# A change to a kernel

A Trainium2 kernel in raw Bass. Each change is traced through the code before it is run; then its result is given, and at the end why.

## The inputs

The reference program's inputs, by name, type and shape:

~~~text
x: float32 [2, 256, 128]
ctx_1024: float32 [2, 512, 128]
mask_BxS2_ff1: float32 [2, 512]
mask_SxS2_bk0: bool [256, 512]
mask_BxS2_ik1: int32 [2, 512]
L0_xattn_w_q: float32 [16, 128, 64]
L0_xattn_w_k: float32 [16, 128, 64]
L0_xattn_w_v: float32 [16, 128, 64]
L0_xattn_w_o: float32 [1024, 128]
L0_xattn_b_o: float32 [128]
L0_ffn_tile_sigs: float32 [8, 128]
L0_ffn_W: float32 [8, 128, 128]
L0_ffn_b: float32 [8, 128]
L1_xattn_Wq: float32 [128, 128]
L1_xattn_Wk: float32 [128, 128]
L1_xattn_Wv: float32 [128, 128]
L1_xattn_Wo: float32 [128, 128]
L1_ffn_Wq: float32 [128, 128]
L1_ffn_bq: float32 [128]
L1_ffn_Wk: float32 [128, 128]
L1_ffn_bk: float32 [128]
L1_ffn_Wv: float32 [128, 128]
L1_ffn_bv: float32 [128]
L1_ffn_Wo: float32 [128, 128]
L1_ffn_bo: float32 [128]
L1_ffn_ln1_g: float32 [128]
L1_ffn_ln1_b: float32 [128]
L1_ffn_ln2_g: float32 [128]
L1_ffn_ln2_b: float32 [128]
L1_ffn_gate_w: float32 [128, 8]
L1_ffn_gate_b: float32 [8]
L1_ffn_W1: float32 [8, 128, 512]
L1_ffn_b1: float32 [8, 512]
L1_ffn_W2: float32 [8, 512, 128]
L1_ffn_b2: float32 [8, 128]
L2_xattn_ln_gamma: float32 [128]
L2_xattn_ln_beta: float32 [128]
L2_xattn_w_q: float32 [128, 1024]
L2_xattn_w_kv: float32 [128, 2048]
L2_xattn_w_out: float32 [1024, 128]
L2_xattn_b_out: float32 [128]
L2_xattn_gate: float32 [1]
L2_ffn_weight: float32 [128, 128]
L2_ffn_bias: float32 [128]
L2_ffn_delta_w: float32 [128, 4]
L2_ffn_delta_act: float32 [1]
L3_xattn_Wq: float32 [128, 128]
L3_xattn_bq: float32 [128]
L3_xattn_Wk: float32 [128, 128]
L3_xattn_bk: float32 [128]
L3_xattn_Wv: float32 [128, 128]
L3_xattn_bv: float32 [128]
L3_ffn_attention_mask: float32 [4, 1, 512, 512]
L3_ffn_position_ids: int32 [4, 512]
L3_ffn_router_w: float32 [128, 1]
L3_ffn_router_b: float32 [1]
L3_ffn_wq: float32 [128, 128]
L3_ffn_wk: float32 [128, 128]
L3_ffn_wv: float32 [128, 128]
L3_ffn_wo: float32 [128, 128]
L3_ffn_w1: float32 [128, 512]
L3_ffn_w2: float32 [512, 128]
L3_ffn_ln1: float32 [128]
L3_ffn_ln2: float32 [128]
~~~

## The kernel

This version passes the check below. Parts that the changes do not touch are left out, as marked.

~~~python
from contextlib import ExitStack
import concourse.bass as bass
from concourse import mybir
F32 = mybir.dt.float32
F16 = mybir.dt.float16
BF16 = mybir.dt.bfloat16
I32 = mybir.dt.int32
U8 = mybir.dt.uint8
ALU = mybir.AluOpType
ACT = mybir.ActivationFunctionType
AX = mybir.AxisListType
P = 128
B, S, D = 2, 256, 128
SK = 512
NT = B * S // P
# ... lines 16 to 18 left out
H = 16
DH = 64
DN = 8
INNER = H * DH
NPAIR = INNER // P
E = 8
# ... lines 25 to 29 left out
BIG = 3.0e38
PARTS = ((0, 0), (1, 0), (0, 1))
# ... lines 32 to 37 stand in the diff
UPH = B * 2
UPI = HPI * UPH
# ... lines 40 to 70 left out
def build(nc, A, out, upto=8):
    with ExitStack() as ctx:
        def sb(name, shape, dt=F32):
            return ctx.enter_context(nc.sbuf_tensor(name, shape, dt))
        named = {}
        def sem(name):
            if name not in named:
                named[name] = ctx.enter_context(nc.semaphore(name.replace(".", "_")))
            return named[name]
        bank = {b: ctx.enter_context(nc.psum_tensor(f"ps{b}", [P, 512], F32))
                for b in ["S0", "S1", "S2", "S3", "T0", "T1", "O", "M"]}
        full = {b: sem(f"full_{b}") for b in bank}
# ... lines 83 to 85 left out
        def take(pe, name, b, times=1):
            at[name] = (b, fills[b])
            if fills[b]:
                pe.wait_ge(free[b], fills[b])
            fills[b] += times
            return bank[b]
        def filled(eng, name, n=0):
            b, k = at[name]
            eng.wait_ge(full[b], k + 1 + n)
            return bank[b]
        def emptied(eng, name, n=0):
            b, k = at[name]
            eng.wait_ge(free[b], k + 1 + n)
        def full_of(name):
            return full[at[name][0]]
        def free_of(name):
            return free[at[name][0]]
        X = sb("X", [P, NT, D])
        ident = sb("ident", [P, P])
# ... lines 105 to 112 left out
        before = sb("before", [P, E, E])
# ... lines 114 to 116 left out
        Amat = sb("Amat", [P, H, D])
        V = sb("V", [P, NC, INNER])
        O = sb("Oall", [P, NT, INNER])
# ... lines 120 to 124 left out
        HT = [O[:, 2 * k:2 * k + 2, :].rearrange("p a c -> p (a c)").rearrange("p (k t) -> p k t", k=NF)
              for k in range(2)]
# ... lines 127 to 135 stand in the diff
        PT = [sb(f"PT{k}", [P, SK]) for k in range(4)]
        PTH = [PT[k][:].bitcast(F16)[:, 0:SK] for k in range(4)]
# ... lines 138 to 154 left out
        XN = [sb(f"XN{k}", [P, NT, D]) for k in range(2)]
        XT = [sb(f"XT{k}", [P, TOK]) for k in range(2)]
        tmp = sb("tmp", [P, NT, D])
# ... lines 158 to 182 left out
        l3wo = sb("l3wo", [P, D])
        l3w1 = sb("l3w1", [P, F])
# ... lines 185 to 191 stand in the diff
        slot_f = sb("slot_f", [P, SLOTS])
        pick = sb("pick", [P, NT, GS])
# ... lines 194 to 219 stand in the diff
        h3 = sb("h3", [P, NF, GS])
        keep = sb("keep", [P, NT])
# ... lines 222 to 230 left out
        route_w = Amat[:, 0:E, :]
        OTN = PT[0][:]
        wrow = PT[0][:].rearrange("p (t j) -> p t j", t=NT)
# ... lines 234 to 241 stand in the diff
        rowp = {n: rows[:, ROW_AT[n], :] for n, _ in ROWS}
        colp = {n: cols[:, E * NF + k:E * NF + k + 1] for k, n in enumerate(COLS)}
# ... lines 244 to 249 left out
        def wide(t):
            return t.unsqueeze(1).broadcast_to([P, NT, D])
# ... lines 252 to 280 left out
        def pe_wide_values(pe, L, parts, banks="S0 S1 S2 S3"):
# ... lines 282 to 284 left out
            for n in parts:
                b = names[n % len(names)]
                ps = take(pe, f"{L}.V{n}", b)
                c, half = n // 2, n % 2
                pe.matmul(ps[:], ctxT[:, c * P:(c + 1) * P], bigw[:, 2, half * 512:(half + 1) * 512],
                          start=True, stop=True).then_inc(full[b], 1)
        def pe_attention(pe, a, KT, xT, last_v):
# ... lines 292 to 303 left out
            def reuse(name, k):
                b, base = at[name]
# ... lines 306 to 419 left out
            pe_tiles(pe, f"{name}.b", "O", lambda t: ohT[:, t * P:(t + 1) * P], lambda t: rows8[:], D)
# ... lines 421 to 428 left out
        def pe_l0f(pe):
# ... lines 430 to 440 left out
            for n in range(2 * NT):
                ps = take(pe, f"L0f.y{n}", f"S{n % 4}")
                half, t = n // NT, n % NT
# ... lines 444 to 463 left out
        def pe_l1f(pe):
# ... lines 465 to 484 left out
            def hidden(i, k2):
                par = k2 % 2
                pe.wait_ge(sem(f"ld.W1_{par}"), 16 * (i + k2 // 2 + 1))
                for k in range(NF):
                    b, base = at[f"moe.h{k}"]
                    pe.wait_ge(free[b], base + 2 * i + k2)
                    pe.matmul(bank[b][:], W1[par][:, k * P:(k + 1) * P], XT[0][:], start=True, stop=True)\
                        .then_inc(full[b], 1)
            def outputs(i, k2):
                b, base = at[f"moe.y{k2}"]
                pe.wait_ge(sem(f"ld.W2_{k2}"), 16 * (i + 1))
                pe.wait_ge(free[b], base + i)
# ... lines 497 to 502 left out
            def rounds(i, last):
                for k2 in range(2):
# ... lines 505 to 510 stand in the diff
                rounds(i, False)
            rounds(E // 2 - 1, True)
        def pe_l2x(pe):
            pe_wide_values(pe, "L2", range(6, 2 * NC))
            pe_ln(pe, "L2x", XN[1])
# ... lines 516 to 519 left out
        def pe_l2f(pe):
# ... lines 521 to 524 left out
            pe.transpose(ps[:, 0:P], sq[:, 9, :], ident[:]).then_inc(full["T0"], 1)
# ... lines 526 to 529 left out
        def pe_l3x(pe):
            pe_ln(pe, "L3x", XN[1])
            emptied(pe, "L3x.xt")
            pe_one(pe, "L3x.q", "M", sq[:, 10, :], XT[1][:])
            pe_attention(pe, L3X, KN, XT[1], ["L3x.v0", "L3x.v1"])
        def pe_l3f(pe):
# ... lines 536 to 543 stand in the diff
            pe_one(pe, "L3f.w", "M", rw_all[:], XT[0][:])
# ... lines 545 to 556 stand in the diff
                for q2 in range(2):
                    t2 = 2 * b + q2
                    for q1 in range(2):
# ... lines 560 to 570 stand in the diff
            pe.wait_ge(sem("ld.L3f"), 6 * 16)
# ... lines 572 to 577 stand in the diff
                mm = pe.transpose(ps[:, k * GS:(k + 1) * GS], ra[:, k * H:(k + 1) * H, :].rearrange("p h d -> p (h d)"),
# ... lines 579 to 605 stand in the diff
            pe.wait_ge(sem("L3f.hn"), 2)
            turned("L3f.x1T", hn[:])
            emptied(pe, "L3f.x1T")
            ps = take(pe, "L3f.h", "O")
            for k in range(NF):
                mm = pe.matmul(ps[:, k * GS:(k + 1) * GS], l3w1[:, k * P:(k + 1) * P], hnT[:], start=True, stop=True)
            mm.then_inc(full["O"], 1)
            emptied(pe, "L3f.h")
            ps = take(pe, "L3f.y", "O")
            for k in range(NF):
                mm = pe.matmul(ps[0:GS, 0:D], h3[:, k, :], l3w2[:, k, :], start=(k == 0), stop=(k == NF - 1))
            mm.then_inc(full["O"], 1)
# ... lines 618 to 620 left out
        def _(pe):
            pe.wait_ge(sem("ident"), 2)
# ... lines 623 to 652 left out
        def act_copy(act, name, dst, n=512):
            ps = filled(act, name)
            nc.scalar.copy(dst, ps[:, 0:n]).then_inc(free_of(name), 1)
        def act_high(act, name, dst, bias=None, scale=1.0):
            ps = filled(act, name)
            src = ps[:] if len(dst.shape) == 2 else ps[:].rearrange("p (k d) -> p k d", d=dst.shape[-1])
            if bias is None:
                ins = nc.scalar.mul(dst, src, scale)
            else:
                ins = nc.scalar.activation(dst, src, ACT.Identity, bias=bias)
# ... lines 663 to 676 left out
        def act_attention(act, a, last_mask=None):
# ... lines 678 to 686 left out
            def exps(i, j):
# ... lines 688 to 691 left out
                if not isinstance(i, int) or i * UPI + j >= 4:
                    b, base = at[f"{n}.T{j % 2}"]
# ... lines 694 to 701 left out
            def proj(h, hh):
                filled(act, f"{n}.proj", h)
                if not isinstance(h, int) or h >= 2:
                    b, base = at[f"{n}.S3"]
# ... lines 706 to 728 left out
        def act_moe(act):
# ... lines 730 to 732 left out
            def gelus(i, k2):
                for k in range(NF):
# ... lines 735 to 737 left out
                    nc.scalar.activation(HT[k2][:, k, :], ps[:], ACT.Gelu,
                                         bias=cols[:, bass.ds((2 * i + k2) * NF + k, 1)]).then_inc(free_of(f"moe.h{k}"), 1)
# ... lines 740 to 745 left out
        def _(act):
# ... lines 747 to 758 left out
            if upto >= 3:
                act_copy(act, "L1x.xt", XT[0][:])
                act_high(act, "L1x.q", q16[:, 0:TOK], scale=float(DN) ** -0.5)
# ... lines 762 to 764 left out
            if upto >= 4:
# ... lines 766 to 769 left out
                act_wide_prep(act, "L2")
# ... lines 771 to 776 stand in the diff
                act_copy(act, "L2x.xt", XT[1][:])
# ... lines 778 to 786 left out
            if upto >= 7:
                act_copy(act, "L3x.xt", XT[1][:])
# ... lines 789 to 798 stand in the diff
                    .then_inc(free_of("L3f.h"), 1)
        @block.vector
        def _(dve):
            chain = [0]
            def link(ins):
                chain[0] += 1
                ins.then_inc(sem("dve_chain"), 1)
                dve.wait_ge(sem("dve_chain"), chain[0])
            def ln(name, src, dst, meanwhile=()):
                for t in range(NT):
                    ins = dve.bn_stats(ln_st[:, t, :], src[:, t, :])
                link(ins)
                for t in range(NT):
                    ins = dve.bn_aggr(ln_mv[:, t, :], ln_st[:, t, :])
# ... lines 813 to 817 left out
                for t in range(NT):
                    dve.tensor_scalar(dst[:, t, :], src[:, t, :], ln_mv[:, t, 0:1], ln_rs[:, t:t + 1],
                                      ALU.subtract, ALU.mult).then_inc(sem(f"{name}.xn"), 1)
            def copy(name, dst, n=512):
                ps = filled(dve, name)
                dve.tensor_copy(dst, ps[:, 0:n]).then_inc(free_of(name), 1)
            def low(name, dst, high, bias=None, scale=None):
# ... lines 825 to 827 left out
                if bias is not None:
                    ins = dve.scalar_tensor_tensor(out=dst, in0=src, scalar=bias, in1=high, op0=ALU.add,
                                                   op1=ALU.subtract)
                elif scale is not None:
                    ins = dve.scalar_tensor_tensor(out=dst, in0=src, scalar=scale, in1=high, op0=ALU.mult,
                                                   op1=ALU.subtract)
                else:
                    ins = dve.tensor_tensor(dst, src, high, ALU.subtract)
                ins.then_inc(free_of(name), 1)
# ... lines 837 to 839 left out
            def wide_prep(L):
# ... lines 841 to 843 left out
                for g in range(1, 4, 2):
                    ps = filled(dve, f"{L}.A{g}")
                    dve.tensor_copy(Amat[:, heads(g), :], ps[:].rearrange("p (c d) -> p c d", c=4))\
                        .then_inc(free_of(f"{L}.A{g}"), 1)
# ... lines 848 to 852 left out
            def mask_prep():
                dve.wait_ge(sem("ld.mask_in"), 16)
                for q in range(2):
                    ins = dve.tensor_copy(tmp32[q], mask_in[:, q, :])
                link(ins)
                for q in range(2):
                    dve.tensor_reduce(any_key[:, q:q + 1], tmp32[q], AX.X, ALU.max)
                    ins = dve.tensor_scalar(mask_n[:, q, :], tmp32[q], 0.0, -1.0e9, ALU.is_equal, ALU.mult)
# ... lines 861 to 863 left out
            def attention(a, bias=None):
# ... lines 865 to 917 left out
                def norm(i, hh):
# ... lines 919 to 922 left out
                    dve.tensor_tensor(O[:, :, bass.ds(col, a.dv)],
                                      ps[:, 0:UPH * a.dv].rearrange("p (t v) -> p t v", t=UPH),
                                      rZ[:, hh % 2, :].unsqueeze(2).broadcast_to([P, UPH, a.dv]), ALU.mult)\
                        .then_inc(free["O"], 1)
# ... lines 927 to 962 left out
            def out_copies(a, chunks):
                for c in range(1, chunks, 2):
                    copy(f"{a.name}.oT{c}", OT[:, c, :])
            def add_out(name, bias):
                ps = filled(dve, name)
                link(dve.tensor_tensor(tmp[:], ps[:].rearrange("p (t d) -> p t d", t=NT), wide(bias), ALU.add))
                link(dve.tensor_tensor(X[:], X[:], tmp[:], ALU.add))
                dve.tensor_copy(small[:, 63:64], small[:, 62:63]).then_inc(free_of(name), 1)
            def choose(src, count):
# ... lines 972 to 982 stand in the diff
                    low(f"L1x.k{g}", KN[:, CTX + g * 512:CTX + (g + 1) * 512], KN[:, g * 512:(g + 1) * 512])
                else:
                    low(f"L1x.v{g}", VNL[:, 4 * g:4 * g + 4, :], VNH[:, 4 * g:4 * g + 4, :])
            def l0f():
                ln("L0f", X, XN[1], [lambda: l1x_low(0, "k"), lambda: l1x_low(1, "k")])
                for g in range(2):
                    l1x_low(g, "v")
                copy("vec", cols[:], NV)
                copy("L0f.sigT", signT[:], E)
# ... lines 992 to 994 left out
                dve.tensor_copy(small[:, 0:1], small[:, 62:63]).then_inc(sem("L0f.factors"), 1)
                done = [0] * NT
                for half in range(2):
                    for k in range(4):
                        for t in range(NT):
# ... lines 1000 to 1006 left out
                            ins = dve.scalar_tensor_tensor(out=X[:, t, :], in0=bank[f"S{t}"][:, k * P:(k + 1) * P],
                                                           scalar=oh8[:, t, 4 * half + k:4 * half + k + 1],
                                                           in1=X[:, t, :], op0=ALU.mult, op1=ALU.add)
                            if k < 3:
                                chain[0] += 1
                                done[t] = chain[0]
                                ins.then_inc(sem("dve_chain"), 1)
                            else:
                                ins.then_inc(free_of(f"L0f.y{n}"), 1)
# ... lines 1016 to 1019 left out
                dve.tensor_tensor(X[:], X[:], ps[:].rearrange("p (t d) -> p t d", t=NT), ALU.add)\
                    .then_inc(free_of("L0f.b"), 1)
                emptied(dve, "L0f.b")
            def copy_rows(name):
                ps = filled(dve, name)
                dve.tensor_copy(ohT[:], ps[0:E, :]).then_inc(free_of(name), 1)
            def l1x():
                ln("L1x", X, XN[0])
                low("L1x.q", q16[:, TOK:2 * TOK], q16[:, 0:TOK], scale=float(DN) ** -0.5)
                dve.tensor_copy(small[:, 0:1], small[:, 62:63]).then_inc(sem("L1x.keys"), 1)
# ... lines 1030 to 1032 left out
                dve.tensor_copy(small[:, 63:64], small[:, 62:63]).then_inc(free_of("L1x.y"), 1)
# ... lines 1034 to 1039 left out
            def l1f():
# ... lines 1041 to 1046 left out
                halves(q16[:, 0:TOK], q16[:, TOK:2 * TOK], Zt[:]).then_inc(free_of("L1f.q"), 1)
                low("L1f.k", KN[:, CTX:CTX + TOK], KN[:, 0:TOK], bias=colp["L1_ffn_bk"])
                ps = filled(dve, "L1f.v")
                link(dve.tensor_tensor(tmp[:], ps[:].rearrange("p (t d) -> p t d", t=NT),
                                       wide(rowp["L1_ffn_bv"]), ALU.add))
                halves(VNH[:, 0:NT, :], VNL[:, 0:NT, :], tmp[:]).then_inc(free_of("L1f.v"), 1)
                dve.tensor_copy(small[:, 0:1], small[:, 62:63]).then_inc(sem("L1f.keys"), 1)
                attention(L1F)
                ps = filled(dve, "L1f.y")
                dve.tensor_tensor(y_sb[:], ps[:].rearrange("p (t d) -> p t d", t=NT), wide(rowp["L1_ffn_bo"]),
                                  ALU.add).then_inc(free_of("L1f.y"), 1)
                emptied(dve, "L1f.y")
# ... lines 1059 to 1064 stand in the diff
                                  shortp["L1_ffn_gate_b"].unsqueeze(1).broadcast_to([P, NT, E]), ALU.add)\
                    .then_inc(free_of("L1f.gate"), 1)
                emptied(dve, "L1f.gate")
                link(dve.tensor_reduce(rank[:], sc8[:], AX.X, ALU.max))
                dve.tensor_tensor(sc8[:], sc8[:], rank[:].unsqueeze(2).broadcast_to([P, NT, E]), ALU.subtract)\
# ... lines 1070 to 1073 left out
                link(dve.tensor_reduce(rank[:], pr8[:], AX.X, ALU.add))
                link(dve.reciprocal(cnt[:], rank[:]))
# ... lines 1076 to 1081 stand in the diff
                emptied(dve, "moe.b")
                def add_up(i, k2):
# ... lines 1084 to 1088 left out
                    for t in range(NT):
                        ins = dve.scalar_tensor_tensor(out=acc[:, t, :], in0=ps[:, t * P:(t + 1) * P],
# ... lines 1091 to 1096 stand in the diff
                    add_up(i, 0)
                    add_up(i, 1)
# ... lines 1099 to 1101 left out
                link(scaled_add(acc, acc, "L1_ffn_ln2_g", "L1_ffn_ln2_b", XN[0]))
                link(dve.tensor_tensor(X[:], X[:], acc[:], ALU.add))
            def l2x():
                ln("L2a", X, y_sb, lows("L2", range(8, 10)))
# ... lines 1106 to 1108 left out
                scaled_add(XN[1], y_sb, "L2_xattn_ln_gamma", "L2_xattn_ln_beta", None).then_inc(sem("L2x.xn"), NT)
# ... lines 1110 to 1121 left out
                dve.tensor_copy(small[:, 63:64], small[:, 62:63]).then_inc(free_of("L2x.y"), 1)
# ... lines 1123 to 1127 left out
            def l3x_v(g):
# ... lines 1129 to 1132 left out
                halves(VNH[:, 4 * g:4 * g + 4, :], VNL[:, 4 * g:4 * g + 4, :], part[:])\
                    .then_inc(free_of(f"L3x.v{g}"), 1)
# ... lines 1135 to 1159 left out
            def l2f():
# ... lines 1161 to 1169 left out
                quantise(y_sb[:].rearrange("p t d -> p (t d)"), acc[:].rearrange("p t d -> p (t d)"), NT * NQ,
                         dlt[:, 4:5].broadcast_to([P, NT * NQ])).then_inc(sem("L2f.xn"), NT)
# ... lines 1172 to 1174 left out
            def l3x():
# ... lines 1176 to 1178 left out
                halves(Qst[0][:, 0:TOK], Qst[0][:, TOK:2 * TOK], Zt[:]).then_inc(free_of("L3x.q"), 1)
                emptied(dve, "L3x.q")
                dve.tensor_copy(small[:, 0:1], small[:, 62:63]).then_inc(sem("L3x.qst"), 1)
                dve.tensor_copy(small[:, 1:2], small[:, 62:63]).then_inc(sem("L3x.keys"), 1)
                attention(L3X, lambda j: row_b[:, (j // 2) * SK:(j // 2 + 1) * SK])
                emptied(dve, "L3x.O")
                link(dve.tensor_tensor(X[:], X[:], O[:, :, 0:D], ALU.add))
            def rms(src, gain, k):
                link(dve.tensor_tensor(hn[:], src, src, ALU.mult))
                link(dve.tensor_reduce(ss[:, 0:1], hn[:], AX.X, ALU.add))
                dve.tensor_scalar(ss[:, 1:2], ss[:, 0:1], 1.0 / D, 1e-6, ALU.mult, ALU.add)\
                    .then_inc(sem("L3f.ms"), 1)
# ... lines 1191 to 1204 stand in the diff
                emptied(dve, "L3f.w")
                link(dve.tensor_tensor(cmp1[:, :, 0:P], wrow, ident[:].unsqueeze(1).broadcast_to([P, NT, P]),
                                       ALU.mult))
                link(dve.tensor_reduce(wcol[:], cmp1[:, :, 0:P], AX.X, ALU.add))
                dve.tensor_copy(xw[:, :, D], wcol[:])
                dve.wait_ge(sem("consts"), 5)
                for t in range(NT):
# ... lines 1212 to 1225 stand in the diff
                                            ALU.is_equal)
# ... lines 1227 to 1306 stand in the diff
                dve.tensor_copy(o3T[:], ps[:, 0:GS]).then_inc(free_of("L3f.oT"), 1)
                ps = filled(dve, "L3f.o2")
                dve.tensor_tensor(x1[:], ps[0:GS, 0:D], xs[:, 0:D], ALU.add).then_inc(free_of("L3f.o2"), 1)
# ... lines 1310 to 1312 left out
                dve.tensor_copy(hnT[:], ps[:, 0:GS]).then_inc(free_of("L3f.x1T"), 1)
                ps = filled(dve, "L3f.y")
# ... lines 1315 to 1327 stand in the diff
            copy("ctxT1", ctxT[:, 512:1024])
            emptied(dve, "ctxT0")
# ... lines 1330 to 1355 left out
            dve.tensor_copy(small[:, 61:62], small[:, 62:63]).then_inc(sem("done"), 1)
        @block.gpsimd
        def _(pool):
# ... lines 1359 to 1361 left out
            def stage_A(a, L):
# ... lines 1363 to 1365 left out
                for h in range(2):
                    pool.tensor_copy(Ast[h][:], Amat[:, h, :]).then_inc(sem(f"{n}.ast"), 1)
# ... lines 1368 to 1399 left out
            pool.memset(ident[:], 0.0).then_inc(sem("ident"), 1)
            pool.wait_ge(sem("ident"), 1)
            pool.affine_select(out=ident[:], in_=ident[:], compare_op=ALU.not_equal, fill=1.0, base=0,
                               pattern=[[-1, P]], channel_multiplier=1).then_inc(sem("ident"), 1)
            pool.wait_ge(sem("half"), 1)
# ... lines 1405 to 1418 stand in the diff
            pool.iota(slot_i[:], [[1, SLOTS]], base=0, channel_multiplier=0).then_inc(sem("pconst"), 1)
            pool.wait_ge(sem("pconst"), 3)
            pool.tensor_copy(slot_f[:], slot_i[:]).then_inc(sem("pconst"), 1)
            pool.wait_ge(sem("pconst"), 4)
            pool.memset(slot_f[:, NSEL:SLOTS], -1.0).then_inc(sem("consts"), 1)
            pool.wait_ge(sem("consts"), 5)
            pool.memset(one[:], 1.0).then_inc(sem("consts"), 1)
            pool.memset(s_half[:], -0.5).then_inc(sem("pconst"), 1)
            pool.wait_ge(sem("pconst"), 5)
            pool.wait_ge(sem("consts"), 6)
# ... lines 1429 to 1453 left out
        def _(sp):
            tiles = "b (t p) d -> p (b t) d"
            sp.dma_start(X[:], A["x"].rearrange(tiles, p=P)).then_inc(sem("ld.x"), 16)
# ... lines 1457 to 1564 left out
~~~

## The check

Each version is built for the chip and then run in the instruction-level simulator with its race detector on. The run must end, and the outputs must be finite and agree with the reference within bounds. A version can fail by a data race, a semaphore race, a deadlock, NaN or inf, wrong values, a read of memory that it has not written, or a refusal by the build. The simulator fills memory that was never written with NaN and refuses most reads of bytes that still belong to an earlier tile.

## Change 1, to the kernel above

~~~diff
--- before.py
+++ after.py
@@ -32,6 +32,7 @@
 SLOTS = 32
 NSEL = int(0.125 * S) - 1
 GS = B * SLOTS
+NXW = D + 1 + DN
 PI = 3.141592653589793
 LN2 = 0.6931471805599453
 HPI = 2
@@ -127,9 +128,9 @@
         cmp1 = O[:, 0, :].rearrange("p (t j) -> p t j", t=NT)
         cmp2 = O[:, 1, :].rearrange("p (t j) -> p t j", t=NT)
         qm = O[:, 2, :].rearrange("p (h k) -> p h k", h=H)
-        s3 = O[0:GS, 3, :].rearrange("p (h k) -> p h k", h=H)
-        p3 = Amat[0:GS, 0:8, :].rearrange("p a c -> p (a c)").rearrange("p (h k) -> p h k", h=H)
-        p3T = Amat[0:GS, 8:16, :].rearrange("p a c -> p (a c)").rearrange("p (h k) -> p h k", h=H)
+        s3 = O[:, 3, 0:H * GS // 2].rearrange("p (k j) -> p k j", j=GS)
+        p3 = Amat[:, 0:4, :].rearrange("p a c -> p (a c)").rearrange("p (k j) -> p k j", j=GS)
+        p3T = Amat[0:GS, 8:16, :]
         Ast = [sb(f"Ast{k}", [P, D]) for k in range(2)]
         Qst = [sb(f"Qst{k}", [P, 2 * TOK], F16) for k in range(2)]
         Pb = [sb(f"Pb{k}", [P, SK]) for k in range(4)]
@@ -185,7 +186,7 @@
         l3w2 = sb("l3w2", [P, NF, D])
         rw_all = sb("rw_all", [P, P])
         wcol = sb("wcol", [P, NT])
-        earlier = sb("earlier", [P, 2, S])
+        later = sb("later", [P, 2, S])
         rank = sb("rank", [P, NT])
         cnt = sb("cnt", [P, NT])
         slot_i = sb("slot_i", [P, SLOTS], I32)
@@ -194,26 +195,28 @@
         amask = sb("amask", [P, NT, S])
         pos_i = sb("pos_i", [NT, P], I32)
         pos_f = sb("pos_f", [NT, P])
-        xw = sb("xw", [P, NT, D + 2])
-        G = sb("G", [P, NT, GS])
-        block_m = sb("block_m", [GS, GS])
-        sel_m = sb("sel_m", [GS, GS])
-        xs = sb("xs", [GS, D + 2])
+        xw = sb("xw", [P, NT, NXW])
+        G = sb("G", [P, NT, 2, GS])
+        block_m = sb("block_m", [P, GS])
+        sel_m = sb("sel_m", [P, GS])
+        par = sb("par", [P, 2])
+        twice = sb("twice", [P, GS])
+        xs = sb("xs", [GS, NXW])
         ss = sb("ss", [GS, 4])
         s_half = sb("s_half", [GS, 1])
         hn = sb("hn", [GS, D])
         hnT = sb("hnT", [P, GS])
         qkv = sb("qkv", [GS, 3, D])
-        inv = sb("inv", [GS, 4])
-        ang = sb("ang", [GS, 8])
-        ang2 = sb("ang2", [GS, 8])
-        trig = sb("trig", [GS, 8])
-        cosb = sb("cosb", [GS, 8])
-        sinb = sb("sinb", [GS, 8])
+        inv = sb("inv", [P, 4])
+        pos_p = sb("pos_p", [P, NT])
+        ang = sb("ang", [P, NT, 8])
+        ang2 = sb("ang2", [P, NT, 8])
         ra = sb("ra", [GS, 2 * H, DN])
         rb = sb("rb", [GS, 2 * H, DN])
         qkT = sb("qkT", [P, 2, GS])
-        mx3 = sb("mx3", [GS, H])
+        mx3 = sb("mx3", [P, H // 2])
+        rz3 = sb("rz3", [P, H // 2, 2])
+        o3p = sb("o3p", [P, D])
         o3 = sb("o3", [GS, D])
         o3T = sb("o3T", [P, GS])
         x1 = sb("x1", [GS, D])
@@ -234,8 +237,8 @@
         pickT = PT[1][0:GS, :]
         sc8 = sb("sc8", [P, NT, E])
         pr8 = sb("pr8", [P, NT, E])
-        g88 = sb("g88", [P, NT, E, E])
-        h88 = sb("h88", [P, NT, E, E])
+        g88 = tmp[:, 0:2, :].rearrange("p a (t e j) -> p (a t) e j", e=E, j=E)
+        h88 = tmp[:, 2:4, :].rearrange("p a (t e j) -> p (a t) e j", e=E, j=E)
         rk8 = sb("rk8", [P, NT, E])
         oh8 = sb("oh8", [P, NT, E])
         small = sb("small", [P, 64])
@@ -505,6 +508,9 @@
                     if not (last and k2 == 1):
                         hidden(i, k2 + 1)
                     outputs(i, k2)
+            pe.wait_ge(sem("L3f.posf"), 1)
+            ps = take(pe, "L3f.pos", "O")
+            pe.transpose(ps[:, 0:NT], pos_f[:], ident[0:NT, 0:NT]).then_inc(full["O"], 1)
             hidden(0, 0)
             pe_onehot_rows(pe, "moe", b2w)
             with pe.Fori(0, E // 2 - 1) as i:
@@ -536,8 +542,6 @@
             def turned(name, src, b="O", parts=GS):
                 ps = take(pe, name, b)
                 pe.transpose(ps[:, 0:parts], src, ident[0:parts, 0:parts]).then_inc(full[b], 1)
-            pe.wait_ge(sem("L3f.posf"), 1)
-            turned("L3f.pos", pos_f[:], "O", NT)
             pe_ln(pe, "L3f", XN[0])
             emptied(pe, "L3f.xt")
             pe.wait_ge(sem("L3f.rw"), 1)
@@ -545,12 +549,8 @@
             pe.wait_ge(sem("L3f.pick"), 1)
             ps = take(pe, "L3f.xs", "S3")
             for t in range(NT):
-                mm = pe.matmul(ps[0:GS, 0:D + 2], pick[:, t, :], xw[:, t, :], start=(t == 0), stop=(t == NT - 1))
+                mm = pe.matmul(ps[0:GS, 0:NXW], pick[:, t, :], xw[:, t, :], start=(t == 0), stop=(t == NT - 1))
             mm.then_inc(full["S3"], 1)
-            ps = take(pe, "L3f.pT", "S0")
-            for t in range(NT):
-                mm = pe.transpose(ps[0:GS, t * P:(t + 1) * P], pick[:, t, :], ident[:])
-            mm.then_inc(full["S0"], 1)
             pe.wait_ge(sem("ld.amask"), 2 * 16)
             ps = take(pe, "L3f.g", "S1")
             for b in range(B):
@@ -560,11 +560,6 @@
                         mm = pe.matmul(ps[:, t2 * GS:(t2 + 1) * GS], amask[:, 2 * b + q1, q2 * P:(q2 + 1) * P],
                                        pick[:, 2 * b + q1, :], start=(q1 == 0), stop=(q1 == 1))
             mm.then_inc(full["S1"], 1)
-            emptied(pe, "L3f.g")
-            ps = take(pe, "L3f.m", "S2")
-            for t in range(NT):
-                mm = pe.matmul(ps[0:GS, 0:GS], G[:, t, :], pick[:, t, :], start=(t == 0), stop=(t == NT - 1))
-            mm.then_inc(full["S2"], 1)
             pe.wait_ge(sem("L3f.hn"), 1)
             turned("L3f.hT", hn[:])
             emptied(pe, "L3f.hT")
@@ -572,6 +567,16 @@
             ps = take(pe, "L3f.qkv", "O")
             pe.matmul(ps[0:GS, 0:3 * D], hnT[:], l3w[:].rearrange("p k d -> p (k d)"), start=True, stop=True)\
                 .then_inc(full["O"], 1)
+            ps = take(pe, "L3f.pT", "S0")
+            for t in range(NT):
+                mm = pe.transpose(ps[0:GS, t * P:(t + 1) * P], pick[:, t, :], ident[:])
+            mm.then_inc(full["S0"], 1)
+            emptied(pe, "L3f.g")
+            ps = take(pe, "L3f.m", "S2")
+            for t in range(NT):
+                mm = pe.matmul(ps[:, 0:GS], G[:, t, :, :].rearrange("p r s -> p (r s)"), pick[:, t, :],
+                               start=(t == 0), stop=(t == NT - 1))
+            mm.then_inc(full["S2"], 1)
             pe.wait_ge(sem("L3f.rope"), 1)
             ps = take(pe, "L3f.qkT", "O")
             for k in range(2):
@@ -579,27 +584,27 @@
                                   ident[0:GS, 0:GS])
             mm.then_inc(full["O"], 1)
             pe.wait_ge(sem("L3f.qm"), 1)
-            for g in range(2):
-                ps = take(pe, f"L3f.s{g}", f"S{g}")
-                for k in range(8):
-                    mm = pe.matmul(ps[0:GS, k * GS:(k + 1) * GS], qm[:, 8 * g + k, :], qkT[:, 1, :],
-                                   start=True, stop=True)
-                mm.then_inc(full[f"S{g}"], 1)
+            ps = take(pe, "L3f.s", "S0")
+            for k in range(H // 2):
+                mm = pe.matmul(ps[:, k * GS:(k + 1) * GS], qm[:, 2 * k:2 * k + 2, :].rearrange("p r s -> p (r s)"),
+                               qkT[:, 1, :], start=True, stop=True)
+            mm.then_inc(full["S0"], 1)
             pe.wait_ge(sem("L3f.exp"), 1)
             for g in range(2):
                 ps = take(pe, f"L3f.pt{g}", f"S{2 + g}")
-                for k in range(8):
-                    mm = pe.transpose(ps[0:GS, k * GS:(k + 1) * GS], p3[:, 8 * g + k, :], ident[0:GS, 0:GS])
+                for k in range(4):
+                    mm = pe.transpose(ps[0:GS, k * P:(k + 1) * P], p3[:, 4 * g + k, :], ident[:])
                 mm.then_inc(full[f"S{2 + g}"], 1)
             for g in range(2):
                 emptied(pe, f"L3f.pt{g}")
             ps = take(pe, "L3f.o", "O")
-            for h in range(H):
-                mm = pe.matmul(ps[0:GS, h * DN:(h + 1) * DN], p3T[:, h, :], qkv[:, 2, h * DN:(h + 1) * DN],
+            for k in range(H // 2):
+                mm = pe.matmul(ps[:, k * 2 * DN:(k + 1) * 2 * DN], p3T[:, k, :], qkv[:, 2, k * 2 * DN:(k + 1) * 2 * DN],
                                start=True, stop=True)
             mm.then_inc(full["O"], 1)
             pe.wait_ge(sem("L3f.o3"), 1)
-            turned("L3f.oT", o3[:])
+            ps = take(pe, "L3f.oT", "O")
+            pe.matmul(ps[:, 0:GS], o3p[:], twice[:], start=True, stop=True).then_inc(full["O"], 1)
             emptied(pe, "L3f.oT")
             ps = take(pe, "L3f.o2", "O")
             pe.matmul(ps[0:GS, 0:D], o3T[:], l3wo[:], start=True, stop=True).then_inc(full["O"], 1)
@@ -771,6 +776,8 @@
                 act_copy(act, "L1g.xt", XT[0][:])
                 act_moe(act)
                 act_wide_values(act, "L2", range(6, 2 * NC))
+                act.wait_ge(sem("L3f.angle"), 1)
+                nc.scalar.activation(xw[:, :, D + 1:NXW], ang[:], ACT.Sin).then_inc(sem("L3f.trig"), 1)
             if upto >= 5:
                 act.wait_ge(sem("ld.short"), 16 * len(SHORT))
                 nc.scalar.activation(tanh_g[:], shortp["L2_xattn_gate"], ACT.Tanh).then_inc(sem("L2x.tanh"), 1)
@@ -789,10 +796,8 @@
                 act_attention(act, L3X)
             if upto >= 8:
                 act_copy(act, "L3f.xt", XT[0][:])
-                act.wait_ge(sem("L3f.angle"), 1)
-                nc.scalar.activation(trig[:], ang[:], ACT.Sin).then_inc(sem("L3f.trig"), 1)
                 act.wait_ge(sem("L3f.s3"), 1)
-                nc.scalar.activation(p3.rearrange("p h k -> p (h k)"), s3.rearrange("p h k -> p (h k)"),
+                nc.scalar.activation(p3.rearrange("p k j -> p (k j)"), s3.rearrange("p k j -> p (k j)"),
                                      ACT.Exp).then_inc(sem("L3f.exp"), 1)
                 ps = filled(act, "L3f.h")
                 nc.scalar.activation(h3[:].rearrange("p k s -> p (k s)"), ps[:, 0:NF * GS], ACT.Gelu_apprx_tanh)\
@@ -972,11 +977,11 @@
                 dve.wait_ge(sem("consts2"), 1)
                 e_ = src[:].unsqueeze(3).broadcast_to([P, NT, E, E])
                 j_ = src[:].unsqueeze(2).broadcast_to([P, NT, E, E])
-                dve.tensor_tensor(g88[:], j_, e_, ALU.is_gt)
-                link(dve.tensor_tensor(h88[:], j_, e_, ALU.is_equal))
-                link(dve.tensor_tensor(h88[:], h88[:], before[:].unsqueeze(1).broadcast_to([P, NT, E, E]), ALU.mult))
-                link(dve.tensor_tensor(g88[:], g88[:], h88[:], ALU.add))
-                link(dve.tensor_reduce(rk8[:], g88[:], AX.X, ALU.add))
+                dve.tensor_tensor(g88, j_, e_, ALU.is_gt)
+                link(dve.tensor_tensor(h88, j_, e_, ALU.is_equal))
+                link(dve.tensor_tensor(h88, h88, before[:].unsqueeze(1).broadcast_to([P, NT, E, E]), ALU.mult))
+                link(dve.tensor_tensor(g88, g88, h88, ALU.add))
+                link(dve.tensor_reduce(rk8[:], g88, AX.X, ALU.add))
                 link(dve.tensor_scalar(oh8[:], rk8[:], count - 0.5, None, ALU.is_lt))
             def l1x_low(g, k):
                 if k == "k":
@@ -1059,6 +1064,7 @@
                 ln("L1fn", y_sb, y_sb)
                 dve.wait_ge(sem("L1fn.xn"), NT)
                 scaled_add(XN[0], y_sb, "L1_ffn_ln1_g", "L1_ffn_ln1_b", XN[1]).then_inc(sem("L1g.xn"), NT)
+                l3_positions()
                 ps = filled(dve, "L1f.gate")
                 dve.wait_ge(sem("ld.short"), 16 * len(SHORT))
                 dve.tensor_tensor(sc8[:], ps[:, 0:NT * E].rearrange("p (t e) -> p t e", e=E),
@@ -1076,6 +1082,7 @@
                 link(dve.tensor_tensor(pr8[:], pr8[:], cnt[:].unsqueeze(2).broadcast_to([P, NT, E]), ALU.mult))
                 choose(pr8, 2)
                 dve.tensor_tensor(oh8[:], oh8[:], pr8[:], ALU.mult).then_inc(sem("moe.factors"), 1)
+                copy("L3f.pos", pos_p[:], NT)
                 copy_rows("moe.cT")
                 ps = filled(dve, "moe.b")
                 dve.tensor_copy(acc[:], ps[:].rearrange("p (t d) -> p t d", t=NT)).then_inc(free_of("moe.b"), 1)
@@ -1091,6 +1098,7 @@
                                                        scalar=oh8[:, t, bass.ds(2 * i + k2, 1)], in1=acc[:, t, :],
                                                        op0=ALU.mult, op1=ALU.add)
                     ins.then_inc(free_of(f"moe.y{k2}"), 1)
+                l3_angles()
                 add_up(0, 0)
                 add_up(0, 1)
                 with dve.Fori(1, E // 2) as i:
@@ -1191,14 +1199,45 @@
                 dve.wait_ge(sem("L3f.rms"), k)
                 dve.scalar_tensor_tensor(out=hn[:], in0=src, scalar=ss[:, 2:3], in1=rowp[gain][0:GS, :],
                                          op0=ALU.mult, op1=ALU.mult).then_inc(sem("L3f.hn"), 1)
-            def l3f():
+            def l3_constants():
+                dve.memset(pick[:], 0.0)
+                dve.memset(par[:], 0.0)
+                link(dve.memset(block_m[:], -1.0e30))
+                for r in range(2):
+                    dve.memset(par[r * GS:(r + 1) * GS, r:r + 1], 1.0)
+                    for b in range(B):
+                        p0 = r * GS + b * SLOTS
+                        ins = dve.memset(block_m[p0:p0 + SLOTS, b * SLOTS:b * SLOTS + NSEL], 0.0)
+                for k in range(4):
+                    ins = dve.memset(inv[:, k:k + 1], 10000.0 ** (-k / 4.0))
+                link(ins)
+            def l3_positions():
                 dve.wait_ge(sem("ld.pos"), 2 * 16)
                 dve.tensor_copy(pos_f[:], pos_i[:]).then_inc(sem("L3f.posf"), 1)
                 dve.tensor_copy(rw_all[:], colp["L3_ffn_router_w"].broadcast_to([P, P])).then_inc(sem("L3f.rw"), 1)
+                dve.tensor_tensor(twice[:], ident[:, 0:GS], ident[:, GS:2 * GS], ALU.add).then_inc(sem("L3f.twice"), 1)
+            def l3_angles():
+                emptied(dve, "L3f.pos")
+                a0, a1 = ang[:, :, 0:4], ang[:, :, 4:8]
+                b0, b1 = ang2[:, :, 0:4], ang2[:, :, 4:8]
+                link(dve.tensor_tensor(a0, inv[:].unsqueeze(1).broadcast_to([P, NT, 4]),
+                                       pos_p[:].unsqueeze(2).broadcast_to([P, NT, 4]), ALU.mult))
+                link(dve.tensor_scalar(b0, a0, 1.0 / (2 * PI), None, ALU.mult))
+                link(dve.tensor_scalar(b0, b0, 1.5 * 2.0 ** 23, None, ALU.add))
+                link(dve.tensor_scalar(b0, b0, 1.5 * 2.0 ** 23, None, ALU.subtract))
+                link(dve.scalar_tensor_tensor(out=a0, in0=b0, scalar=-6.28125, in1=a0, op0=ALU.mult, op1=ALU.add))
+                link(dve.scalar_tensor_tensor(out=a0, in0=b0, scalar=-(2 * PI - 6.28125), in1=a0, op0=ALU.mult,
+                                              op1=ALU.add))
+                link(dve.tensor_scalar(a1, a0, PI / 2, None, ALU.add))
+                link(dve.tensor_scalar(b1, a1, PI, -2 * PI, ALU.is_gt, ALU.mult))
+                link(dve.tensor_tensor(a1, a1, b1, ALU.add))
+                dve.tensor_scalar(ang[:], ang[:], -3.1415925, 3.1415925, ALU.max, ALU.min)\
+                    .then_inc(sem("L3f.angle"), 1)
+            def l3f():
                 ln("L3f", X, XN[0])
                 dve.wait_ge(sem("L3f.xn"), NT)
                 dve.tensor_copy(xw[:, :, 0:D], XN[0][:])
-                copy("L3f.pos", xw[:, :, D + 1], NT)
+                dve.wait_ge(sem("L3f.trig"), 1)
                 ps = filled(dve, "L3f.w")
                 dve.tensor_scalar(wrow.rearrange("p t j -> p (t j)"), ps[:], shortp["L3_ffn_router_b"], None,
                                   ALU.add).then_inc(free_of("L3f.w"), 1)
@@ -1212,14 +1251,13 @@
                     b, q = t // 2, t % 2
                     batch = wrow[:, 2 * b:2 * b + 2, :].rearrange("p t j -> p (t j)")
                     dve.tensor_scalar(cmp2[:, t, :], batch, wcol[:, t:t + 1], None, ALU.is_ge)
-                    link(dve.scalar_tensor_tensor(out=cmp1[:, t, :], in0=batch, scalar=wcol[:, t:t + 1],
-                                                  in1=earlier[:, q, :], op0=ALU.is_equal, op1=ALU.mult))
-                    link(dve.scalar_tensor_tensor(out=cmp1[:, t, :], in0=batch, scalar=wcol[:, t:t + 1],
-                                                  in1=cmp1[:, t, :], op0=ALU.is_gt, op1=ALU.add))
-                dve.tensor_reduce(rank[:], cmp1, AX.X, ALU.add)
-                link(dve.tensor_reduce(cnt[:], cmp2, AX.X, ALU.add))
+                    ins = dve.scalar_tensor_tensor(out=cmp1[:, t, :], in0=batch, scalar=wcol[:, t:t + 1],
+                                                   in1=later[:, q, :], op0=ALU.is_equal, op1=ALU.mult)
+                link(ins)
+                dve.tensor_reduce(cnt[:], cmp2, AX.X, ALU.add)
+                link(dve.tensor_reduce(rank[:], cmp1, AX.X, ALU.add))
                 dve.tensor_scalar(keep[:], cnt[:], NSEL + 0.5, None, ALU.is_gt)
-                link(dve.memset(pick[:], 0.0))
+                link(dve.tensor_tensor(rank[:], cnt[:], rank[:], ALU.subtract))
                 for t in range(NT):
                     b = t // 2
                     ins = dve.tensor_scalar(pick[:, t, b * SLOTS:(b + 1) * SLOTS], slot_f[:], rank[:, t:t + 1], None,
@@ -1227,80 +1265,64 @@
                 link(ins)
                 dve.tensor_copy(small[:, 0:1], small[:, 62:63]).then_inc(sem("L3f.pick"), 1)
                 ps = filled(dve, "L3f.xs")
-                dve.tensor_copy(xs[:], ps[0:GS, 0:D + 2]).then_inc(free_of("L3f.xs"), 1)
+                dve.tensor_copy(xs[:], ps[0:GS, 0:NXW]).then_inc(free_of("L3f.xs"), 1)
                 emptied(dve, "L3f.xs")
                 rms(xs[:, 0:D], "L3_ffn_ln1", 1)
-                ps = filled(dve, "L3f.pT")
-                dve.tensor_copy(pickT, ps[0:GS, :]).then_inc(free_of("L3f.pT"), 1)
                 ps = filled(dve, "L3f.g")
-                dve.tensor_copy(G[:].rearrange("p t s -> p (t s)"), ps[:, 0:NT * GS]).then_inc(free_of("L3f.g"), 1)
-                pos = xs[:, D + 1:D + 2]
-                for k in range(4):
-                    dve.memset(inv[:, k:k + 1], 10000.0 ** (-k / 4.0))
-                link(dve.memset(small[:, 2:3], 0.0))
-                link(dve.tensor_scalar(ang[:, 0:4], inv[:], pos, None, ALU.mult))
-                link(dve.tensor_scalar(ang2[:, 0:4], ang[:, 0:4], 1.0 / (2 * PI), None, ALU.mult))
-                link(dve.tensor_scalar(ang2[:, 0:4], ang2[:, 0:4], 1.5 * 2.0 ** 23, None, ALU.add))
-                link(dve.tensor_scalar(ang2[:, 0:4], ang2[:, 0:4], 1.5 * 2.0 ** 23, None, ALU.subtract))
-                link(dve.scalar_tensor_tensor(out=ang[:, 0:4], in0=ang2[:, 0:4], scalar=-6.28125, in1=ang[:, 0:4],
-                                              op0=ALU.mult, op1=ALU.add))
-                link(dve.scalar_tensor_tensor(out=ang[:, 0:4], in0=ang2[:, 0:4], scalar=-(2 * PI - 6.28125),
-                                              in1=ang[:, 0:4], op0=ALU.mult, op1=ALU.add))
-                link(dve.tensor_scalar(ang[:, 4:8], ang[:, 0:4], PI / 2, None, ALU.add))
-                link(dve.tensor_scalar(ang2[:, 4:8], ang[:, 4:8], PI, -2 * PI, ALU.is_gt, ALU.mult))
-                link(dve.tensor_tensor(ang[:, 4:8], ang[:, 4:8], ang2[:, 4:8], ALU.add))
-                dve.tensor_scalar(ang[:], ang[:], -3.1415925, 3.1415925, ALU.max, ALU.min)\
-                    .then_inc(sem("L3f.angle"), 1)
+                dve.tensor_copy(G[:], ps[:, 0:NT * GS].rearrange("p (t s) -> p t s", t=NT).unsqueeze(2)
+                                .broadcast_to([P, NT, 2, GS])).then_inc(free_of("L3f.g"), 1)
                 ps = filled(dve, "L3f.hT")
                 dve.tensor_copy(hnT[:], ps[:, 0:GS]).then_inc(free_of("L3f.hT"), 1)
-                dve.wait_ge(sem("L3f.trig"), 1)
-                dve.tensor_copy(cosb[:, 0:4], trig[:, 4:8])
-                dve.tensor_copy(cosb[:, 4:8], trig[:, 4:8])
-                dve.tensor_scalar(sinb[:, 0:4], trig[:, 0:4], -1.0, None, ALU.mult)
-                link(dve.tensor_copy(sinb[:, 4:8], trig[:, 0:4]))
+                for t in range(NT):
+                    ins = dve.scalar_tensor_tensor(out=X[:, t, :], in0=XN[0][:, t, :], scalar=keep[:, t:t + 1],
+                                                   in1=X[:, t, :], op0=ALU.mult, op1=ALU.add)
+                link(ins)
                 ps = filled(dve, "L3f.qkv")
                 dve.tensor_copy(qkv[:].rearrange("p k d -> p (k d)"), ps[0:GS, 0:3 * D]).then_inc(free_of("L3f.qkv"), 1)
                 emptied(dve, "L3f.qkv")
                 qk = qkv[:, 0:2, :].rearrange("p k (h d) -> p (k h) d", d=DN)
-                dve.tensor_tensor(ra[:], qk, cosb[:].unsqueeze(1).broadcast_to([GS, 2 * H, DN]), ALU.mult)
-                dve.tensor_tensor(rb[:, :, 0:4], qk[:, :, 4:8], sinb[:, 0:4].unsqueeze(1).broadcast_to([GS, 2 * H, 4]),
-                                  ALU.mult)
-                link(dve.tensor_tensor(rb[:, :, 4:8], qk[:, :, 0:4],
-                                       sinb[:, 4:8].unsqueeze(1).broadcast_to([GS, 2 * H, 4]), ALU.mult))
-                dve.tensor_tensor(ra[:], ra[:], rb[:], ALU.add).then_inc(sem("L3f.rope"), 1)
-                link(dve.memset(block_m[:], -1.0e30))
-                for b in range(B):
-                    ins = dve.memset(block_m[b * SLOTS:(b + 1) * SLOTS, b * SLOTS:b * SLOTS + NSEL], 0.0)
-                link(ins)
+                half = [GS, 2 * H, DN // 2]
+                sin = xs[:, D + 1:D + 5].unsqueeze(1).broadcast_to(half)
+                cos = xs[:, D + 5:D + 9].unsqueeze(1).broadcast_to(half)
+                dve.tensor_tensor(ra[:, :, 0:4], qk[:, :, 0:4], cos, ALU.mult)
+                dve.tensor_tensor(ra[:, :, 4:8], qk[:, :, 4:8], cos, ALU.mult)
+                dve.tensor_tensor(rb[:, :, 0:4], qk[:, :, 4:8], sin, ALU.mult)
+                link(dve.tensor_tensor(rb[:, :, 4:8], qk[:, :, 0:4], sin, ALU.mult))
+                dve.tensor_tensor(ra[:, :, 0:4], ra[:, :, 0:4], rb[:, :, 0:4], ALU.subtract)
+                dve.tensor_tensor(ra[:, :, 4:8], ra[:, :, 4:8], rb[:, :, 4:8], ALU.add).then_inc(sem("L3f.rope"), 1)
+                ps = filled(dve, "L3f.pT")
+                dve.tensor_copy(pickT, ps[0:GS, :]).then_inc(free_of("L3f.pT"), 1)
                 ps = filled(dve, "L3f.m")
-                dve.tensor_tensor(sel_m[:], ps[0:GS, 0:GS], block_m[:], ALU.add).then_inc(free_of("L3f.m"), 1)
+                dve.tensor_tensor(sel_m[:], ps[:, 0:GS], block_m[:], ALU.add).then_inc(free_of("L3f.m"), 1)
                 ps = filled(dve, "L3f.qkT")
                 dve.tensor_copy(qkT[:].rearrange("p k s -> p (k s)"), ps[:, 0:2 * GS]).then_inc(free_of("L3f.qkT"), 1)
                 emptied(dve, "L3f.qkT")
                 dve.tensor_tensor(qm, qkT[:, 0, :].unsqueeze(1).broadcast_to([P, H, GS]),
                                   heads_of[:].unsqueeze(2).broadcast_to([P, H, GS]), ALU.mult).then_inc(sem("L3f.qm"), 1)
                 emptied(dve, "L3f.m")
-                for g in range(2):
-                    ps = filled(dve, f"L3f.s{g}")
-                    dve.tensor_tensor(s3[:, 8 * g:8 * g + 8, :], ps[0:GS, :].rearrange("p (h k) -> p h k", h=8),
-                                      sel_m[:].unsqueeze(1).broadcast_to([GS, 8, GS]), ALU.add)\
-                        .then_inc(free_of(f"L3f.s{g}"), 1)
-                for g in range(2):
-                    emptied(dve, f"L3f.s{g}")
+                pairs = [P, H // 2, GS]
+                ps = filled(dve, "L3f.s")
+                dve.tensor_tensor(s3, ps[:].rearrange("p (k j) -> p k j", j=GS), sel_m[:].unsqueeze(1).broadcast_to(pairs),
+                                  ALU.add).then_inc(free_of("L3f.s"), 1)
+                emptied(dve, "L3f.s")
                 link(dve.tensor_reduce(mx3[:], s3, AX.X, ALU.max))
-                dve.tensor_tensor(s3, s3, mx3[:].unsqueeze(2).broadcast_to([GS, H, GS]), ALU.subtract)\
+                dve.tensor_tensor(s3, s3, mx3[:].unsqueeze(2).broadcast_to(pairs), ALU.subtract)\
                     .then_inc(sem("L3f.s3"), 1)
                 dve.wait_ge(sem("L3f.exp"), 1)
                 link(dve.tensor_reduce(mx3[:], p3, AX.X, ALU.add))
                 link(dve.reciprocal(mx3[:], mx3[:]))
+                link(dve.tensor_tensor(rz3[:], mx3[:].unsqueeze(2).broadcast_to([P, H // 2, 2]),
+                                       par[:].unsqueeze(1).broadcast_to([P, H // 2, 2]), ALU.mult))
                 for g in range(2):
                     ps = filled(dve, f"L3f.pt{g}")
-                    dve.tensor_copy(p3T[:, 8 * g:8 * g + 8, :], ps[0:GS, :].rearrange("p (h k) -> p h k", h=8))\
+                    dve.tensor_copy(p3T[:, 4 * g:4 * g + 4, :].rearrange("p k s -> p (k s)"), ps[0:GS, :])\
                         .then_inc(free_of(f"L3f.pt{g}"), 1)
                 ps = filled(dve, "L3f.o")
-                link(dve.tensor_tensor(o3[:].rearrange("p (h d) -> p h d", d=DN),
-                                       ps[0:GS, 0:D].rearrange("p (h d) -> p h d", d=DN),
-                                       mx3[:].unsqueeze(2).broadcast_to([GS, H, DN]), ALU.mult))
+                dve.wait_ge(sem("L3f.twice"), 1)
+                link(dve.tensor_tensor(o3p[:].rearrange("p (h d) -> p h d", d=DN),
+                                       ps[:, 0:D].rearrange("p (h d) -> p h d", d=DN),
+                                       rz3[:].rearrange("p k r -> p (k r)").unsqueeze(2).broadcast_to([P, H, DN]),
+                                       ALU.mult))
                 dve.tensor_copy(small[:, 3:4], small[:, 62:63]).then_inc(free_of("L3f.o"), 1)
                 dve.tensor_copy(small[:, 4:5], small[:, 62:63]).then_inc(sem("L3f.o3"), 1)
                 ps = filled(dve, "L3f.oT")
@@ -1315,13 +1337,10 @@
                 dve.tensor_tensor(x1[:], ps[0:GS, 0:D], x1[:], ALU.add).then_inc(free_of("L3f.y"), 1)
                 emptied(dve, "L3f.y")
                 dve.tensor_scalar(o3[:], x1[:], xs[:, D:D + 1], None, ALU.mult).then_inc(sem("L3f.proc"), 1)
-                for t in range(NT):
-                    ins = dve.scalar_tensor_tensor(out=X[:, t, :], in0=XN[0][:, t, :], scalar=keep[:, t:t + 1],
-                                                   in1=X[:, t, :], op0=ALU.mult, op1=ALU.add)
-                link(ins)
                 ps = filled(dve, "L3f.sc")
                 link(dve.tensor_tensor(X[:], X[:], ps[:].rearrange("p (t d) -> p t d", t=NT), ALU.add))
             link(dve.memset(small[:], 0.0))
+            l3_constants()
             dve.memset(minus_half[:], -0.5).then_inc(sem("half"), 1)
             dve.wait_ge(sem("ld.x"), 16)
             ln("L0x", X, XN[0])
@@ -1405,14 +1424,14 @@
             rstd("L0x")
             pool.memset(heads_of[:], float(DN) ** -0.5).then_inc(sem("consts"), 1)
             pool.memset(before[:], 1.0).then_inc(sem("consts"), 1)
-            pool.memset(earlier[:], 1.0).then_inc(sem("consts"), 1)
+            pool.memset(later[:], 1.0).then_inc(sem("consts"), 1)
             pool.wait_ge(sem("consts"), 3)
             pool.affine_select(out=heads_of[:], in_=heads_of[:], compare_op=ALU.is_ge, fill=0.0, base=0,
                                pattern=[[-DN, H]], channel_multiplier=1).then_inc(sem("pconst"), 1)
             pool.affine_select(out=before[:], in_=before[:], compare_op=ALU.is_gt, fill=0.0, base=0,
                                pattern=[[1, E], [-1, E]], channel_multiplier=0).then_inc(sem("consts2"), 1)
-            pool.affine_select(out=earlier[:], in_=earlier[:], compare_op=ALU.is_gt, fill=0.0, base=0,
-                               pattern=[[P, 2], [-1, S]], channel_multiplier=1).then_inc(sem("consts"), 1)
+            pool.affine_select(out=later[:], in_=later[:], compare_op=ALU.is_gt, fill=0.0, base=1,
+                               pattern=[[-P, 2], [1, S]], channel_multiplier=-1).then_inc(sem("consts"), 1)
             pool.wait_ge(sem("pconst"), 1)
             pool.affine_select(out=heads_of[:], in_=heads_of[:], compare_op=ALU.is_ge, fill=0.0, base=DN - 1,
                                pattern=[[DN, H]], channel_multiplier=-1).then_inc(sem("pconst"), 1)
~~~

### Trace

1. Hunks in order.
   - `NXW = 137`.
   - `s3`, `p3`, `p3T` reshaped over O row 3 and Amat.
   - `earlier` becomes `later`. `xw`, `G`, `xs`, `ang` and `block_m` change shape. `par`, `twice`, `pos_p`, `rz3`, `o3p` are new. `trig`, `cosb`, `sinb` are removed.
   - `g88`, `h88` move into `tmp`.
   - PE: the `L3f.pos` transpose (bank O) moves ahead of the MoE loop. `pT` (S0) and `m` (S2) move after `qkv`. Scores use S0 only, `pt0`/`pt1` stay on S2/S3, and `oT` becomes a matmul.
   - ACT: `Sin` moves after the L2 values and writes `xw`.
   - DVE: constants go first, positions and angles into `l1f`, the rank formula is new, the attention tail works on head pairs, and the X update moves earlier.
   - Pool: `later` mask.

2. Views and space. `tmp[:, 0:2, :]` holds 256 elements, and with e=j=8 it gives t=2, so `(a t)` = 4 = NT. `s3` is 8*64 = 512 elements of a 1024 row. `p3` is Amat rows 0..3 (512) and `p3T` is rows 8..15 as [64, 8, 128]. No overlap. Space: the two removed 1024-byte tiles offset G (+1024), o3p (+512), twice (+256), xw (+112) and smaller ones, about 36 bytes net. The total cannot be formed.

3. Does `g88` in `tmp` destroy live data? In `l1f`, `halves(VNH..., tmp[:])` reads `tmp` long before `choose(pr8, 2)`, with a whole attention and `emptied(dve, "L1f.y")` between. Inside `choose` each dependent step is linked, and the last reader of `g88` is the linked reduce into `rk8`. The printed `tmp` users are on DVE; hidden ones cannot be judged.

4. Constants. `pick`, `par` and `block_m` memsets precede a link, and sub-block writes follow it. Block starts r*64+b*32 are 0, 32, 64, 96. `par[0:64,0]` and `par[64:128,1]` become 1. `inv` is linked before `l3_angles`. Only the live 32-slot halves of `pick` are rewritten later, so the zeros survive in the printed code.

5. Early position path: can it deadlock? DVE issues `L1g.xn`, then `l3_positions`, which waits `ld.pos` ≥ 32 and posts `L3f.posf` before waiting for the gate. PE waits `posf`, takes O, transposes [4,128] into `ps[:, 0:4]`, then runs `hidden(0, 0)` and the one-hot rows. DVE posts `moe.factors`, copies `L3f.pos` (freeing O), then `copy_rows`, then `moe.b`. The orders agree.

6. Might O already be reserved for many MoE fills, so that `take` waits for future frees? `hidden` and `outputs` use `at` entries, and between `hidden(0, 0)` and the loop only `pe_onehot_rows` runs, which itself takes O for `moe.b`. A prior long reservation of O would already block that take, so the printed line closes this.

7. Could `ld.pos` be queued behind MoE weight loads gated on MoE progress? The SP lines are left out. `pos_i` has its own buffer, but the queue position is not visible. This remains a residual risk, not a finding.

8. Angles. `emptied(dve, "L3f.pos")` orders `pos_p`, and each in-place step on `ang` is linked. The final clamp posts `L3f.angle`. ACT waits for it, after L2 values that do not delay DVE's post, and writes 8 columns from 129 to 136. DVE waits `L3f.trig` before posting `L3f.pick`, which PE waits for before reading `xw`, so ACT's write reaches PE through DVE. DVE writes columns 0..127 and column D, so all 137 are written.

9. Rank. The select keeps 1 where 1 - p - 128q + j > 0, meaning j at or after the token, itself included. `cnt` counts greater plus equal; subtracting equal-and-not-earlier leaves greater plus equal-earlier, the old rank. At the first token with no ties, cnt = g+1 and the subtracted count is 1, giving g. `keep` reads `cnt` before anything overwrites it.

10. PE/DVE order in L3f. PE: xs(S3), g(S1), hT, qkv(O), pT(S0), m(S2), wait rope, qkT(O), wait qm, s(S0), wait exp, pt0(S2), pt1(S3), o(O). DVE: xs, rms, g, hT, X update, qkv, rope, pT, m, qkT, qm, s, wait exp, pt, o. `emptied(pe, "L3f.g")` is met before DVE needs qkv. S0 for `s` is freed by the pT copy, and S2 for pt0 by `m`. No cycle appears.

11. Rope. Columns D+1..D+4 are sine and D+5..D+8 cosine, matching a0 and a0+π/2. The first half is x·cos minus y·sin and the second y·cos plus x·sin, as before. The link on the last `rb` write precedes the combining pair, and `rope` is on the last instruction.

12. Head pairs. `qm[:, 2k:2k+2, :]` gives 128 stationary columns; eight outputs of 64 fill 512 fp32, one bank. Each is a lone `start=True` matmul, so the Trainium skill's rule that a start clears only the bits, not the data, leaves earlier blocks intact. `G` copied for both r makes `m` 128 rows. Transposed `p3[:, 4g+k, :]` is [64,128], four per bank.

13. Output. Product k covers 16 columns for both heads on both row halves; `rz3` = 1/z times `par` zeroes the wrong head. `twice[p, j]` is 1 at p=j and p=j+64, so `o3p.T @ twice` folds the halves into [128, 64]. `twice` reads `ident` after DVE has waited on many PE fills, and PE waited `ident` ≥ 2. `o3p` is linked before `L3f.o3`.

14. Moved X update: `keep` and XN[0] are ready, and the printed L3f code reads X next only at the final linked add. The `link(ins)` covers it.

15. Weighing. No printed line shows a fault. The riskiest new access is ACT's early write of `xw`, closed by `dve.wait_ge(sem("L3f.trig"), 1)` before `L3f.pick`. The unseen place of the `ld.pos` load is the main doubt; if it fails, a hang there would come first. The forecast is a pass.

Verdict before the run: it passes the check (chance of passing: 76 in 100).

### Result

The version passed the check.

## Why change 1 passed

A near version deadlocked:

~~~text
DeadlockException: Deadlock detected!
simulate(): machine quiescent with 29 timeline(s) still parked — deadlock:
  core 0 I-2676: parked on SemWait { wait: SyncWait { sync_type: semaphore, id: 114, ant_name: Some("free_O"), wait_mode: sem_ge_imm, wait_value: Some(52), wait_reg: None }, receive_overhead_ns: 29 }
  core 0 I-4703: parked on SemWait { wait: SyncWait { sync_type: semaphore, id: 100, ant_name: Some("full_S0"), wait_mode: sem_ge_imm, wait_value: Some(63), wait_reg: None }, receive_overhead_ns: 8 }
[cut]
~~~

From that version to this one:

~~~diff
--- before.py
+++ after.py
@@ -1083,4 +1083,5 @@
                 choose(pr8, 2)
                 dve.tensor_tensor(oh8[:], oh8[:], pr8[:], ALU.mult).then_inc(sem("moe.factors"), 1)
+                copy("L3f.pos", pos_p[:], NT)
                 copy_rows("moe.cT")
                 ps = filled(dve, "moe.b")
@@ -1217,5 +1218,4 @@
                 dve.tensor_tensor(twice[:], ident[:, 0:GS], ident[:, GS:2 * GS], ALU.add).then_inc(sem("L3f.twice"), 1)
             def l3_angles():
-                copy("L3f.pos", pos_p[:], NT)
                 emptied(dve, "L3f.pos")
                 a0, a1 = ang[:, :, 0:4], ang[:, :, 4:8]
~~~

The riskiest place is bank O in the MoE prologue. PE issues `ps = take(pe, "L3f.pos", "O")`, then `hidden(0, 0)`, then `pe_onehot_rows(pe, "moe", b2w)`, which fills O again (`pe_tiles(pe, f"{name}.b", "O", ...)`). That later `take` waits `free[O]` until DVE has copied `L3f.pos` out.

The passing version has `copy("L3f.pos", pos_p[:], NT)` before `copy_rows("moe.cT")` and `filled(dve, "moe.b")`, so DVE empties O in the order in which PE fills it.

The near version has the copy in `l3_angles`, called after the wait for `moe.b`. PE then waits for the release of the position fill, while DVE waits for a fill that PE has not issued. The message fits: I-2676 parked on `free_O` ≥ 52 is likely PE. I-4703 on `full_S0` ≥ 63 is likely a consumer of later matmuls that PE never reaches. The message names no engines and is cut, so DVE's wait is not seen.

The rule comes from the code: `take` waits for every earlier fill of the bank to be released, so a consumer must release a fill before it waits for anything that its producer issues behind the next `take` of that bank.

On a chip. No chip run of this version is shown, and a pass in the simulator leaves that open.

The trace in hindsight. Step 5 decided it: it set PE's order beside DVE's and found that the copy of `L3f.pos` frees O before `copy_rows` and `moe.b`. The 36 bytes of step 2, the 137 columns of step 8 and the one-bank counts of step 12 hold on recount. Step 7 rested on the left-out SP lines and step 6 on left-out `take` calls; the pass settles both doubts for the simulator, with no hang from the place of the `ld.pos` load or from a reservation of O. The trace checked that the orders agree but did not say that moving the copy behind `moe.b` would deadlock.

To carry over. When a fill of a shared PSUM bank is moved ahead of other fills, list the producer's `take` order and the consumer's waits and releases for that bank, and check that each fill is released before the consumer waits on anything issued behind the bank's next `take`.
